# A change to a kernel

A Trainium2 kernel in raw Bass. Each change is traced through the code before it is run; then its result is given, and at the end why.

## The inputs

From the reference program:

~~~python
kernel_name = 'mk_macaron_d1_jaxref_r8_c6a4de'
~~~

The reference program's inputs, by name, type and shape:

~~~text
L0_attn_x: float32 [8, 1024, 128]
L0_attn_Wq: float32 [128, 128]
L0_attn_Wk: float32 [128, 128]
L0_attn_Wv: float32 [128, 128]
L0_attn_Wo: float32 [128, 128]
L0_attn_bo: float32 [128]
L0_ffn_Wg: float32 [8, 128, 512]
L0_ffn_Wu: float32 [8, 128, 512]
L0_ffn_Wd: float32 [8, 512, 128]
~~~

## The kernel

This version passes the check below. Parts that the changes do not touch are left out, as marked.

~~~python
from collections import defaultdict
from contextlib import ExitStack
import concourse.bass as bass
from concourse import mybir
P = 128
F32 = mybir.dt.float32
F16 = mybir.dt.float16
I32 = mybir.dt.int32
ALU = mybir.AluOpType
ACT = mybir.ActivationFunctionType
AX = mybir.AxisListType
LN_EPS = 1e-5
# ... lines 13 to 18 stand in the diff
PACE = 10
ATT_STEP = 102
NORM_LEAD = 18
SPARE = 680
def macaron_program(nc, x_d, wq_d, wk_d, wv_d, wo_d, bo_d, wg_d, wu_d, wd_d, out_d):
    B, L, E = x_d.shape
    X, _, FF = wg_d.shape
    D = E // HEADS
    T = 512
    TT = T // P
    BB = L // T
    NB = B * BB
# ... lines 31 to 37 stand in the diff
    seg_of = {fb: s for s, fb in enumerate(segs)}
    NS = len(segs)
    NU = NS * NC
    assert B == 8 and len(seg_of) == 2 * NB
    pe_at, act_at, dve_at, pool_at, sp_at = (defaultdict(list) for _ in range(5))
    load, pair, held = defaultdict(int), {}, {}
    def room(t, n):
        share = {t: min(n, SPARE - load[t])}
        if share[t] < min(n, 192):
            return None
        while sum(share.values()) < n:
            t += 1
            share[t] = min(n - sum(share.values()), SPARE)
            if load[t] + share[t] > SPARE:
                return None
        return share
    def vector(t, kind, i, n, two=False):
        while True:
            share = room(t, n)
            if share and not (two and any(pair.get(u) == "pool" for u in share)):
# ... lines 58 to 66 left out
    def gpsimd(t, kind, i, units):
        while any(t + k in pair for k in range(units)):
            t += 1
        pair.update({t + k: "pool" for k in range(units)})
        pool_at[t].append((kind, i))
        return t + units
    def take(t, kind, i, then=None):
        while t in held or t + 1 in held or (then and room(t + 1, T + 64) is None):
            t += 1
        held[t] = held[t + 1] = (kind, i)
        pe_at[t].append((kind, i))
        if then:
            vector(t + 1, then, i, T + 64)
        return t
    normed = {"": 0, "att_": 0}
    def layer_norm(t, i, of):
        t = vector(t, of + "stats", i, SPARE)
        t = vector(t, of + "aggr", i, SPARE // 2)
        pool_at[t].append((of + "rstd", i))
        t = vector(t + 2, of + "shift", i, 64)
        t = max(t, normed[of])
        for j in range(TT):
            act_at[t + j].append((of + "norm", TT * i + j))
        act_at[t + TT].append((of + "hi", i))
        t = vector(t + TT + 1, of + "lo", i, T + 64)
# ... lines 92 to 111 stand in the diff
        act_at[t + 1].append(("watt_copy", i))
        if w != "o":
            t = vector(t + 2, "watt_max", i, SPARE)
            t = take(t + 1, "watt_spread", i, "watt_scale")
            act_at[t + 3].append(("watt_hi", i))
            vector(t + 4, "watt_lo", i, 256)
    def att_head(b, at):
        for j, a in enumerate(blocks_of(b)):
            t = layer_norm(max(at + 8 * j, NC * (seg_of[1, a] + 1) + LAG + 4), a, "att_")
            gpsimd(t, "x_bias", a, 1)
            t = take(t + 3, "proj_k", a)
            act_at[t + 1].append(("k_evac", a))
            t = take(t + 2, "proj_q", a)
            act_at[t + 1].append(("q_evac", a))
            t = take(t + 2, "proj_v", a)
            act_at[t + 1].append(("v_evac", a))
        t += 2
        while (t - LAG + 4) % NC < 8 or any(load[t + k] or act_at[t + k] for k in range(1, 4)):
            t += 1
        act_at[t].append(("exp", b))
        load.update({t + k: SPARE for k in range(1, 4)})
# ... lines 133 to 145 left out
    def att_rounds(b, stored, t, before, rounds):
# ... lines 147 to 154 left out
        for d in range(D):
# ... lines 156 to 160 left out
            sp_at[max(v - 6, stored)].append(("k_rep", r))
            sp_at[max(v - 6, stored)].append(("q_rep", r))
# ... lines 163 to 170 left out
        for a in blocks_of(b):
            t = take(t + 1, "wo", a, "att_resid")
        assert t + 2 <= NC * seg_of[2, b * BB] - NORM_LEAD
        return t, u
    exp_at, heads, ends = [], [], (0, 0)
    for b in range(B + 1):
        if b < B:
            heads.append(att_head(b, NC + LAG + 4 + ATT_STEP * b))
        if b:
            ends = att_rounds(b - 1, *heads[b - 1], *ends)
    FIRST, LAST = -1, NU + LAG + 8
# ... lines 182 to 188 stand in the diff
        down_in[max(later[n + LAG], max(down_in, default=0))].append(n)
# ... lines 190 to 196 stand in the diff
        def sb(name, shape, dt=F32):
            return ctx.enter_context(nc.sbuf_tensor(name, shape, dt))
        wg_hi, wg_lo = sb("wg_hi", [P, NC * P], F16), sb("wg_lo", [P, NC * P], F16)
        wu_hi, wu_lo = sb("wu_hi", [P, NC * P], F16), sb("wu_lo", [P, NC * P], F16)
        wd_hi, wd_lo = sb("wd_hi", [P, NC * P], F16), sb("wd_lo", [P, NC * P], F16)
        x_tok = sb("x_tok", [P, NB * TT, E])
        n_raw = NC * P
# ... lines 204 to 206 left out
        arena = sb("arena", [P, max(3 * n_raw, sum(n for _, n in names))])
        raw_g, raw_u, raw_d = (arena[:, i * n_raw:(i + 1) * n_raw] for i in range(3))
# ... lines 209 to 216 left out
        silu_sb = sb("silu_sb", [P, 3, T])
        NH = 8
        h_hi, h_lo = sb("h_hi", [P, NH, T], F16), sb("h_lo", [P, NH, T], F16)
        down_sb = sb("down_sb", [P, T])
        NX = 2
        xn, xa = sb("xn", [P, NX, 2, T], F16), sb("xa", [P, BB, 2, T], F16)
        xn_hi, xn_lo, xa_hi, xa_lo = xn[:, :, 0, :], xn[:, :, 1, :], xa[:, :, 0, :], xa[:, :, 1, :]
        xn_tok = sb("xn_tok", [P, 2, T])
        half_tok = sb("half_tok", [P, 4, 2, T], F16)
        stats = sb("stats", [P, 4, TT, 6])
        mean_var = sb("mean_var", [P, 4, TT, 2])
        var_eps, rstd = sb("var_eps", [P, 4, TT]), sb("rstd", [P, 4, TT])
# ... lines 229 to 235 stand in the diff
        watt_lo = [sb(f"w{w}_lo", [P, P], F16) for w in "qkv"]
# ... lines 237 to 249 stand in the diff
        rep_d = nc.dram_tensor("rep_scratch", (B, 2, P, L), F32, kind="Internal").ap()
        term_d = nc.dram_tensor("term_scratch", (B, D, P, P), F32, kind="Internal").ap()
        rden_d = nc.dram_tensor("rden_scratch", (B, HEADS, L), F32, kind="Internal").ap()
        sems = {}
        def sem(name):
            if name not in sems:
                sems[name] = ctx.enter_context(nc.semaphore(name))
            return sems[name]
        x_rows = x_d.rearrange("b l e -> (b l) e")
        out_rows = out_d.rearrange("b l e -> (b l) e")
        def block_rows(rows, blk):
            return rows[blk * T:(blk + 1) * T, :].rearrange("(t p) e -> p t e", p=P)
        def x_block(blk):
            return x_tok[:, blk * TT:(blk + 1) * TT, :]
        def x_flat(blk):
# ... lines 265 to 270 stand in the diff
        @block.sync
        def _(sp):
# ... lines 273 to 288 stand in the diff
            sp.dma_start(bo_all[:, :], bo_d.rearrange("(a e) -> a e", a=1).to_broadcast([P, E])).then_inc(sem("bo_in"), 16)
            for blk in range(2, NB):
                load_x(blk)
            for n in range(FIRST, LAST):
                for kind, i in sp_at[n]:
                    if kind == "T":
                        sp.wait_ge(sem("lo"), i + 1)
                        if i >= NX:
                            sp.wait_ge(sem("up"), NC * (i - NX + 1))
                        sp.dma_start_transpose(xn[:, i % NX, :, :].rearrange("p h (t q) -> p (h t) q", q=P),
                                               half_tok[:, i % 2, :, :].rearrange("p h n -> p (h n)")
                                               ).then_inc(sem(f"xn_T{i % NX}"), 16)
                    elif kind == "att_T":
                        sp.wait_ge(sem("att_lo"), i + 1)
                        if i >= BB:
                            sp.wait_ge(sem("proj_v"), i - BB + 1)
                        sp.dma_start_transpose(xa[:, i % BB, :, :].rearrange("p h (t q) -> p (h t) q", q=P),
                                               half_tok[:, 2 + i % 2, :, :].rearrange("p h n -> p (h n)")
                                               ).then_inc(sem(f"xa_T{i % BB}"), 16)
                    elif kind == "store_k":
                        sp.wait_ge(sem("phi_k"), BB * (i + 1))
                        sp.dma_start(rep_d[i, 0, :, :], ka).then_inc(sem("store_k"), 16)
                    elif kind == "store_q":
                        sp.wait_ge(sem("phi_q"), BB * (i + 1))
                        sp.dma_start(rep_d[i, 1, :, :], qa).then_inc(sem("store_q"), 16)
                    elif kind == "k_rep":
                        b, d = divmod(i, D)
                        sp.wait_ge(sem("store_k"), 16 * (b + 1))
                        if i >= NR:
                            sp.wait_ge(sem("k_v"), BB * (i - NR + 1))
                        src = rep_d[b, 0, :, :].rearrange("(h d) t -> h d t", d=D)[:, d:d + 1, :]
                        sp.dma_start(ring("k_rep", i), src.to_broadcast([HEADS, D, L])).then_inc(sem(f"k_rep{i % NR}"), 16)
                    elif kind == "q_rep":
                        b, d = divmod(i, D)
                        sp.wait_ge(sem("store_q"), 16 * (b + 1))
                        if i >= NR:
                            sp.wait_ge(sem("q_state"), BB * (i - NR + 1))
                        src = rep_d[b, 1, :, :].rearrange("(h d) t -> h d t", d=D)[:, d:d + 1, :]
                        sp.dma_start(ring("q_rep", i), src.to_broadcast([HEADS, D, L])).then_inc(sem(f"q_rep{i % NR}"), 16)
                    elif kind == "den_store":
                        sp.wait_ge(sem("q_z"), BB * (i + 1))
                        sp.dma_start(term_d[i, :, :, :].rearrange("c p t -> p c t"), ql.rearrange("p (c t) -> p c t", c=D)).then_inc(sem("den_store"), 16)
                    elif kind == "den_load":
                        sp.wait_ge(sem("den_store"), 16 * (i + 1))
                        if i:
                            sp.wait_ge(sem("att_out"), BB * i)
                        sp.dma_start(rden, term_d[i, :, :, :].rearrange("c (h d) t -> (c h) (d t)", d=D)
                                     ).then_inc(sem("den_load"), 16)
                    elif kind == "rden_store":
                        sp.wait_ge(sem("recip"), i + 1)
                        sp.dma_start(rden_d[i, :, :].rearrange("h (c t) -> c h t", c=D), den_all[:, :]
                                     ).then_inc(sem("rden_store"), 16)
                    elif kind == "rden_load":
                        sp.wait_ge(sem("rden_store"), 16 * (i + 1))
# ... lines 343 to 349 stand in the diff
        @block.tensor
        def _(pe):
            def take_turn(kind, i):
                before = turn[kind, i] - 1
                if before >= 0:
                    was, k = turns[before]
                    pe.wait_ge(sem(consumer[was]), k + 1)
# ... lines 357 to 363 stand in the diff
                    made = pe.transpose(misc_ps[:, cols(t, P)], xn_tok[:, 0, cols(t, P)], ident[:, :])
                made.then_inc(sem("norm_T"), 1)
            def gate(n):
                s, c = divmod(n, NC)
                i, bank = s % NX, gate_ps[n % NG]
                if n == 0:
                    pe.wait_ge(sem("lo"), 1)
# ... lines 371 to 377 stand in the diff
                pe.matmul(bank[:, :], wg_hi[:, cols(c, P)], xn_lo[:, i, :], start=False, stop=False)
                pe.matmul(bank[:, :], wg_lo[:, cols(c, P)], xn_hi[:, i, :], start=False, stop=True).then_inc(sem("gate"), 1)
            def up(n):
# ... lines 381 to 387 stand in the diff
                pe.matmul(bank[:, :], wu_hi[:, cols(c, P)], xn_lo[:, i, :], start=False, stop=False)
                pe.matmul(bank[:, :], wu_lo[:, cols(c, P)], xn_hi[:, i, :], start=False, stop=True).then_inc(sem("up"), 1)
            def down(n):
                s, c = divmod(n, NC)
# ... lines 392 to 403 stand in the diff
                pe.matmul(misc_ps[:, :], watt_hi[w][:, :], xa_lo[:, j, :], start=False, stop=False)
# ... lines 405 to 414 stand in the diff
                if 0 <= n < NU:
# ... lines 416 to 425 stand in the diff
                            made = pe.transpose(misc_ps[:, cols(t, P)], down_sb[:, cols(t, P)], ident[:, :])
                        made.then_inc(sem("out_T"), 1)
                    elif kind == "proj_k":
                        pe.wait_ge(sem(f"xa_T{i % BB}"), 16 * (i // BB + 1))
                        pe.wait_ge(sem("watt_lo"), 2)
# ... lines 431 to 440 left out
                    elif kind == "wo":
# ... lines 442 to 444 left out
                        for t in range(TT):
                            made = pe.matmul(misc_ps[:, cols(t, P)], num[:, cols(i % BB * TT + t, P)], watt_t[3][:, :],
                                             start=True, stop=True)
                        made.then_inc(sem("wo"), 1)
                    elif kind == "watt_T":
                        pe.wait_ge(sem(f"watt_in{i}"), 16)
                        take_turn(kind, i)
                        pe.transpose(misc_ps[:, 0:P], watt_raw[i][:, :], ident[:, :]).then_inc(sem("watt_T"), 1)
# ... lines 453 to 486 stand in the diff
            for t in range(TT):
                norm(0, t, 0, "norm")
            act.wait_ge(sem("norm_T"), 1)
            act.activation(xn_hi[:, 0, :], misc_ps[:, :], ACT.Copy).then_inc(sem("hi"), 1)
            weight_high("g", wg_hi, raw_g, G, 0)
# ... lines 492 to 504 stand in the diff
                    elif kind == "wu_hi":
                        weight_high("u", wu_hi, raw_u, U, i)
                    elif kind == "wd_hi":
                        weight_high("d", wd_hi, raw_d, DN, i)
                    elif kind == "norm":
                        k, t = divmod(i, TT)
                        if t == 0:
                            act.wait_ge(sem("shift"), k + 1)
                            act.wait_ge(sem("lo"), k)
                        norm(segs[k][1], t, k % 2, "norm")
                    elif kind == "hi":
# ... lines 516 to 518 left out
                        act.activation(half_tok[:, i % 2, 0, :], xn_tok[:, 0, :], ACT.Copy).then_inc(sem("hi"), 1)
# ... lines 520 to 526 left out
                    elif kind == "att_hi":
# ... lines 528 to 530 left out
                        act.activation(half_tok[:, 2 + i % 2, 0, :], xn_tok[:, 1, :], ACT.Copy).then_inc(sem("att_hi"), 1)
                    elif kind == "k_evac":
# ... lines 533 to 539 left out
                        act.activation(kl[:, cols(j)], misc_ps[:, :], ACT.Relu, scale=unscale[K]).then_inc(sem("k_evac"), 1)
                    elif kind == "q_evac":
# ... lines 542 to 547 left out
                        act.activation(ql[:, cols(j)], misc_ps[:, :], ACT.Relu, scale=unscale[Q]).then_inc(sem("q_evac"), 1)
# ... lines 549 to 560 left out
                    elif kind == "watt_copy":
                        act.wait_ge(sem("watt_T"), i + 1)
                        act.activation(watt_t[i][:, :], misc_ps[:, 0:P], ACT.Copy).then_inc(sem("watt_copy"), 1)
                    elif kind == "watt_hi":
                        act.wait_ge(sem("watt_scale"), i + 1)
                        act.activation(watt_hi[i][:, :], watt_t[i][:, :], ACT.Copy, scale=scale[Q + i]
                                       ).then_inc(sem("watt_hi"), 1)
        @block.vector
        def _(dve):
            def norm_stats(blk, k, out):
                for t in range(TT):
                    made = dve.bn_stats(stats[:, k, t, :], x_tok[:, blk * TT + t, :])
                made.then_inc(sem(out), 1)
            def norm_aggr(k, done, value, out):
                dve.wait_ge(sem(done), value)
                for t in range(TT):
                    made = dve.bn_aggr(mean_var[:, k, t, :], stats[:, k, t, :])
                made.then_inc(sem("mean_var"), 1)
                chain["mean_var"] += 1
                dve.wait_ge(sem("mean_var"), chain["mean_var"])
                dve.tensor_scalar(var_eps[:, k, :], mean_var[:, k, :, 1], LN_EPS, None, ALU.add).then_inc(sem(out), 1)
            def norm_shift(k, done, value, out):
# ... lines 583 to 626 stand in the diff
                dve.tensor_tensor(h_lo[:, n % NH, :], up_ps[n % NUP][:, :], h_hi[:, n % NH, :], ALU.subtract
                                  ).then_inc(sem("h_lo"), 1)
            chain = {"scale": 0, "mean_var": 0}
            dve.wait_ge(sem("x_in0"), 16)
# ... lines 631 to 681 stand in the diff
                            dve.wait_ge(sem(f"x_in{blk}"), 16)
                        else:
                            dve.wait_ge(sem("att_resid"), blk + 1)
                        norm_stats(blk, i % 2, "stats")
                    elif kind == "aggr":
                        norm_aggr(i % 2, "stats", i + 1, "var_eps")
                    elif kind == "shift":
                        norm_shift(i % 2, "rstd", i + 1, "shift")
                    elif kind == "lo":
                        dve.wait_ge(sem("hi"), i + 1)
# ... lines 692 to 703 stand in the diff
                    elif kind == "att_shift":
                        norm_shift(2 + i % 2, "att_rstd", i + 1, "att_shift")
                    elif kind == "att_lo":
                        dve.wait_ge(sem("att_hi"), i + 1)
                        dve.tensor_tensor(half_tok[:, 2 + i % 2, 1, :], xn_tok[:, 1, :], half_tok[:, 2 + i % 2, 0, :],
                                          ALU.subtract).then_inc(sem("att_lo"), 1)
                    elif kind == "phi_k":
                        dve.wait_ge(sem("exp_k"), i // BB + 1)
                        j = i % BB
                        dve.scalar_tensor_tensor(ka[:, cols(j)], ka[:, cols(j)], 1.0, kl[:, cols(j)], ALU.min, ALU.add
                                                 ).then_inc(sem("phi_k"), 1)
                    elif kind == "phi_q":
                        dve.wait_ge(sem("exp_q"), i // BB + 1)
                        j = i % BB
                        dve.scalar_tensor_tensor(qa[:, cols(j)], qa[:, cols(j)], 1.0, ql[:, cols(j)], ALU.min, ALU.add
                                                 ).then_inc(sem("phi_q"), 1)
                    elif kind == "z_scan":
# ... lines 721 to 724 left out
                        first = kl[:, j * T - 1:j * T] if j else 0.0
                        dve.tensor_tensor_scan(kl[:, cols(j)], ka[:, cols(j)], ka[:, cols(j)], first, ALU.add, ALU.bypass
                                               ).then_inc(sem("z_scan"), 1)
                    elif kind == "kv_scan":
# ... lines 729 to 733 left out
                        first = buf[:, j * T - 1:j * T] if j else 0.0
# ... lines 735 to 753 left out
                    elif kind == "recip":
# ... lines 755 to 757 left out
                        dve.reciprocal(den_all[:, :], den_all[:, :]).then_inc(sem("recip"), 1)
                    elif kind == "att_out":
# ... lines 760 to 762 left out
                        dve.tensor_tensor(num[:, cols(j)], num[:, cols(j)], rden[:, cols(j)], ALU.mult
                                          ).then_inc(sem("att_out"), 1)
                    elif kind == "att_resid":
                        dve.wait_ge(sem("wo"), i + 1)
                        dve.wait_ge(sem("x_bias"), i + 1)
                        dve.tensor_tensor(x_flat(i), misc_ps[:, :], x_flat(i), ALU.add).then_inc(sem("att_resid"), 1)
                    elif kind == "watt_max":
                        dve.wait_ge(sem("watt_copy"), i + 1)
                        dve.tensor_reduce(amax_row[Q + i], watt_t[i][:, :], AX.X, ALU.max, apply_absolute_value=True
                                          ).then_inc(sem("watt_row"), 1)
                        dve.wait_ge(sem("watt_row"), i + 1)
# ... lines 774 to 785 stand in the diff
                                                 ALU.mult, ALU.subtract).then_inc(sem("watt_lo"), 1)
                if 0 <= n - 1 < NU:
                    low(n - 1)
        @block.gpsimd
        def _(pool):
# ... lines 791 to 796 stand in the diff
            pool.wait_ge(sem("pool_zero"), 1)
            pool.affine_select(out=ident[:, :], in_=ident[:, :], compare_op=ALU.not_equal, fill=1.0,
                               base=0, pattern=[[-1, P]], channel_multiplier=1).then_inc(sem("pool_const"), 1)
            pool.wait_ge(sem("pool_half"), 1)
# ... lines 801 to 807 stand in the diff
                    elif kind == "x_bias":
                        if i == 0:
                            pool.wait_ge(sem("bo_in"), 16)
                        pool.wait_ge(sem("att_norm"), TT * (i + 1))
                        bias = bo_all[:, :].rearrange("p (a e) -> p a e", a=1).to_broadcast([P, TT, E])
                        pool.tensor_tensor(x_block(i), x_block(i), bias, ALU.add).then_inc(sem("x_bias"), 1)
                    elif kind == "q_z":
# ... lines 815 to 817 left out
                        pool.tensor_tensor(ql[:, cols(j)], qa[:, cols(j)], kl[:, cols(j)], ALU.mult).then_inc(sem("q_z"), 1)
                    elif kind == "k_v":
# ... lines 820 to 826 left out
                        for j in range(BB):
                            pool.tensor_tensor(ring("kv", i)[:, cols(j)], ring("k_rep", i)[:, cols(j)],
                                               v_T[:, cols(b % 2 * BB + j)],
                                               ALU.mult).then_inc(sem("k_v"), 1)
# ... lines 831 to 839 left out
def kernel(**inputs):
# ... lines 841 to 846 left out
    for name in _INS:
        a = _np.ascontiguousarray(inputs[name])
        arrays[f"in_{name}"] = a
        args.append(nc.dram_tensor(f"in_{name}", a.shape, _mybir.dt.from_np(a.dtype), kind="ExternalInput").ap())
# ... lines 851 to 855 left out
~~~

## The check

Each version is built for the chip and then run in the instruction-level simulator with its race detector on. The run must end, and the outputs must be finite and agree with the reference within bounds. A version can fail by a data race, a semaphore race, a deadlock, NaN or inf, wrong values, a read of memory that it has not written, or a refusal by the build. The simulator fills memory that was never written with NaN and refuses most reads of bytes that still belong to an earlier tile. The race detector takes semaphore waits and drains, with what follows from them, as order. Queue order serves between TensorE's matmuls and transposes, except in the row-tile case below; on another engine it does not order a compute instruction's write after an earlier compute instruction's read, whatever the distance. It also counts as data races, when nothing orders them, two engines on one PSUM bank and 32-partition quadrant, reads included; two matmuls from different row tiles of one tiling mode into one bank and quadrant; and two Pool instructions in which different Q7 cores both read or both write the same 16 partitions, the cores being counted from each operand's start partition. A wait on an engine's compute instruction covers its earlier compute instructions. Most reads of SBUF or PSUM bytes last written under another tensor's name are refused, padding included.

## Change 1, to the kernel above

~~~diff
--- before.py
+++ after.py
@@ -13,6 +13,7 @@
 ATT_EPS = 1e-5
 HEADS = 16
 W_EXP = 4
+MIN_EXP = 40
 H_EXP = 2 * (7 + W_EXP + 1) - 15
 EXP_MASK = 0x7F800000
 LAG = 4
@@ -31,7 +32,15 @@
     SL = FF // P
     NC = X * SL
     NP = 4
+    NU_A = NC // NP
     assert E == P and BB == 2 and FF % P == 0 and L % T == 0 and X % NP == 0
+    MAXIMA = [(0, "w_scale", 1), (0, "w_max", (0, 1)), (1, "w_max", (0, 2)), (2, "w_max", (0, 3)),
+              (3, "w_max", (1, 1)), (4, "w_max", (1, 2)), (5, "w_max", (1, 3)), (5, "w_diag", 2), (6, "w_scale", 2),
+              (8, "w_max", (2, 1)), (9, "w_max", (2, 2)), (10, "w_max", (2, 3)), (10, "w_diag", 3), (11, "w_scale", 3),
+              (14, "h_scales", 0)]
+    SPREADS = [(-1, 1), (5, 2), (10, 3)]
+    LATE = {("d", 0): 1, ("g", 2): 6, ("u", 2): 7, ("d", 2): 11}
+    VECTOR_LOW = {("d", 0): 2, ("g", 2): 7, ("u", 2): 7}
     order = [(1, 0), (1, 1), (1, 2), (1, 3), (2, 0), (1, 4), (2, 1), (1, 5), (2, 2), (1, 6), (1, 7)]
     order += [(2, b) for b in range(3, B)]
     segs = [(f, b * BB + j) for f, b in order for j in range(BB)]
@@ -92,20 +101,32 @@
         sp_at[t].append((of + "T", i))
         normed[of] = t
         return t + 1
-    for x in range(1, X):
-        for w, lead in (("g", -1), ("u", 0), ("d", 5)):
-            act_at[SL * (x - 1) + lead].append(("w" + w + "_hi", x))
-            t = SL * (x - 1) + lead + 1
-            load[t] += SPARE
-            dve_at[t].append(("w" + w + "_lo", x))
+    for x in range(X):
+        for w, lead in (("g", -4), ("u", -3), ("d", 1)):
+            t = LATE.get((w, x), SL * x + lead)
+            if x or w == "d":
+                act_at[t].append(("w" + w + "_hi", x))
+                if (w, x) in VECTOR_LOW:
+                    dve_at[VECTOR_LOW[w, x]].append(("w" + w + "_lo", x))
+                    load[VECTOR_LOW[w, x]] += SPARE
+                else:
+                    pool_at[t].append(("w" + w + "_lo", x))
+    for t, kind, i in MAXIMA:
+        dve_at[t].append((kind, i))
+        load[t] += SPARE
+    for t, i in SPREADS:
+        held[t] = held[t + 1] = ("spread", i)
+        pe_at[t].append(("spread", i))
     def blocks_of(b):
         return range(b * BB, (b + 1) * BB)
     for s, (f, blk) in enumerate(segs):
         if s:
             layer_norm(NC * s - NORM_LEAD, s, "")
-        t = take(NC * (s + 1) + LAG + 1, "out_T", s, "resid")
+        if s == 0:
+            take(NU_A + LAG + 1, "out_T", 0, "resid")
+        t = take(NC * (s + 1) + LAG + 1, "out_T", s + 1, "resid")
         if f == 2:
-            sp_at[t + 2].append(("out", s))
+            sp_at[t + 2].append(("out", s + 1))
     t = NC // 2
     for i, w in enumerate("qkvo"):
         t = take(t + 2, "watt_T", i)
@@ -182,7 +203,7 @@
     down_in = defaultdict(list)
     later = {}
     for n in range(NU):
-        later[n + LAG] = n + LAG + (n % NC == 0)
+        later[n + LAG] = n + LAG + (n % NC == 0 or n == NU_A)
     for t in exp_at:
         later.update({t - 3: t + 1, t - 2: t + 1, t - 1: t + 2, t: t + 2})
     for n in range(NU):
@@ -190,7 +211,7 @@
     consumer = {"norm_T": "lo", "out_T": "resid", "proj_k": "k_evac", "proj_q": "q_evac",
                 "proj_v": "v_evac", "wo": "att_resid", "watt_T": "watt_copy",
                 "watt_spread": "watt_scale", "spread": "w_scale"}
-    turns = [("norm_T", 0), ("spread", 0), ("spread", 1), ("spread", 2)]
+    turns = [("norm_T", 0), ("spread", 0)]
     turns += [held[t] for t in sorted(held) if held.get(t - 1) != held[t]]
     turn = {use: i for i, use in enumerate(turns)}
     with ExitStack() as ctx:
@@ -229,7 +250,7 @@
         shift = sb("shift", [P, 4, TT])
         minus_half = sb("minus_half", [P, TT])
         ident, ones = sb("ident", [P, P]), sb("ones", [P, P])
-        max_diag = sb("max_diag", [P, P])
+        max_diag = sb("max_diag", [P, 2, P])
         watt_raw = [sb(f"w{w}_raw", [P, P]) for w in "qkvo"]
         watt_t = [sb(f"w{w}_T", [P, P]) for w in "qkvo"]
         watt_hi = [sb(f"w{w}_hi", [P, P], F16) for w in "qkv"]
@@ -237,13 +258,21 @@
         bo_all = sb("bo_all", [P, P])
         den_all = sb("den_all", [P, HEADS * L // P])
         warm = sb("warm", [P, TT])
-        amax_part = sb("amax_part", [P, 3, NP])
-        scal = sb("scal", [P, 40])
+        scal = sb("scal", [P, 64])
+        amax_part = sb("amax_part", [P, 3, NP - 1])
         def col(i):
             return scal[:, i:i + 1]
-        amax_row, amax_all, pow2, scale, unscale = ([col(6 * k + i) for i in range(6)] for k in range(5))
-        h_scale, gu_unscale, out_scale = col(30), col(31), col(32)
-        G, U, DN, Q, K, V = range(6)
+        def cells(j, k, m=1):
+            return scal[:, 9 * j + k:9 * j + k + m]
+        amax_row, amax_all, pow2, scale, unscale = ([cells(j, k) for k in range(9)] for j in range(5))
+        G, U, DN, Q, K, V = (0, 2), (1, 3), (4, 5), 6, 7, 8
+        h_first, h_scale, gu_unscale = [col(45), col(46)], [col(47), col(48)], [col(49), col(50)]
+        out_scale, out_rec = [col(51), col(52), col(53)], col(54)
+        def group(n):
+            return int(n % NC >= NU_A)
+        raw_of = (raw_g, raw_u, raw_d)
+        def piece(w, i):
+            return raw_of[w][:, i * n_raw // NP:(i + 1) * n_raw // NP]
         psum = [ctx.enter_context(nc.psum_tensor(f"bank{i}", [P, T], F32)) for i in range(8)]
         NG, NUP = 3, 3
         gate_ps, up_ps, down_ps, misc_ps = psum[0:3], psum[3:6], psum[6], psum[7]
@@ -265,6 +294,13 @@
             return x_block(blk).rearrange("p t e -> p (t e)")
         def cols(j, n=T):
             return slice(j * n, (j + 1) * n)
+        def by_vector(w, x):
+            return x == 0 and w != "d" or (w, x) in VECTOR_LOW
+        def low_of(w, x):
+            return sem(f"w{w}_lo" if by_vector(w, x) else f"w{w}_lo_pool")
+        def low_count(w, x):
+            return sum(by_vector(w, y) == by_vector(w, x) for y in range(x + 1))
+        SPREAD = [(0, 2), (4, 1), (2, 2), (5, 1)]
         def added(r):
             return BB * (r // D * (D - 1) + r % D)
         block = ctx.enter_context(nc.Block())
@@ -273,16 +309,19 @@
             def load_x(blk):
                 sp.dma_start(x_block(blk), block_rows(x_rows, blk)).then_inc(sem(f"x_in{blk}"), 16)
             load_x(0)
-            step = n_raw // NP
-            for w, raw, src in (("g", raw_g, wg_d), ("u", raw_u, wu_d)):
-                for i in range(NP):
-                    sp.dma_start(raw[:, cols(i, step)].rearrange("p (x f) -> p x f", f=FF),
-                                 src[i * X // NP:(i + 1) * X // NP, :, :].rearrange("x e f -> e x f")
-                                 ).then_inc(sem(f"w{w}_in{i}"), 16)
-            for i in range(NP):
-                sp.dma_start(raw_d[:, cols(i, step)].rearrange("p (c e) -> p c e", e=E),
-                             wd_d[i * X // NP:(i + 1) * X // NP, :, :].rearrange("x (j p) e -> p (x j) e", p=P)
-                             ).then_inc(sem(f"wd_in{i}"), 16)
+            def load_w(w, i):
+                pair = slice(i * X // NP, (i + 1) * X // NP)
+                if w < 2:
+                    sp.dma_start(piece(w, i).rearrange("p (x f) -> p x f", f=FF),
+                                 (wg_d, wu_d)[w][pair, :, :].rearrange("x e f -> e x f")).then_inc(sem(f"w{w}_in{i}"), 16)
+                else:
+                    sp.dma_start(piece(w, i).rearrange("p (c e) -> p c e", e=E),
+                                 wd_d[pair, :, :].rearrange("x (j p) e -> p (x j) e", p=P)).then_inc(sem(f"w{w}_in{i}"), 16)
+            for w in range(3):
+                load_w(w, 0)
+            for w in range(3):
+                for i in range(1, NP):
+                    load_w(w, i)
             load_x(1)
             for i, src in enumerate((wq_d, wk_d, wv_d, wo_d)):
                 sp.dma_start(watt_raw[i][:, :], src).then_inc(sem(f"watt_in{i}"), 16)
@@ -343,7 +382,7 @@
                         src = rden_d[i, :, :].rearrange("h (a t) -> h a t", a=1)
                         sp.dma_start(rden, src.to_broadcast([HEADS, D, L])).then_inc(sem("rden_load"), 16)
                     elif kind == "out":
-                        blk = segs[i][1]
+                        blk = segs[i - 1][1]
                         sp.wait_ge(sem("resid"), i + 1)
                         sp.dma_start(block_rows(out_rows, blk), x_block(blk)).then_inc(sem("out"), 16)
             sp.wait_ge(sem("out"), 16 * NB)
@@ -357,7 +396,9 @@
             def spread(i):
                 pe.wait_ge(sem("w_diag"), i + 1)
                 take_turn("spread", i)
-                pe.matmul(misc_ps[:, 0:P], ones[:, :], max_diag[:, :], start=True, stop=True).then_inc(sem("spread"), 1)
+                for j in range(SPREAD[i][1]):
+                    made = pe.matmul(misc_ps[:, cols(j, P)], ones[:, :], max_diag[:, j, :], start=True, stop=True)
+                made.then_inc(sem("spread"), 1)
             def norm_T():
                 pe.wait_ge(sem("norm"), TT)
                 for t in range(TT):
@@ -371,7 +412,7 @@
                 elif c == 0:
                     pe.wait_ge(sem(f"xn_T{i}"), 16 * ((s - 1) // NX + 1 if i else s // NX))
                 if s == 0 and c % SL == 0:
-                    pe.wait_ge(sem("wg_lo"), c // SL + 1)
+                    pe.wait_ge(low_of("g", c // SL), low_count("g", c // SL))
                 if n >= NG:
                     pe.wait_ge(sem("silu"), n - NG + 1)
                 pe.matmul(bank[:, :], wg_hi[:, cols(c, P)], xn_hi[:, i, :], start=True, stop=False)
@@ -381,7 +422,7 @@
                 s, c = divmod(n, NC)
                 i, bank = s % NX, up_ps[n % NUP]
                 if s == 0 and c % SL == 0:
-                    pe.wait_ge(sem("wu_lo"), c // SL + 1)
+                    pe.wait_ge(low_of("u", c // SL), low_count("u", c // SL))
                 if n >= NUP:
                     pe.wait_ge(sem("h_lo"), n - NUP + 1)
                 pe.matmul(bank[:, :], wu_hi[:, cols(c, P)], xn_hi[:, i, :], start=True, stop=False)
@@ -392,12 +433,13 @@
                 i = n % NH
                 pe.wait_ge(sem("h_lo"), n + 1)
                 if s == 0 and c % SL == 0:
-                    pe.wait_ge(sem("wd_lo"), c // SL + 1)
-                if c == 0 and s:
-                    pe.wait_ge(sem("down_evac"), s)
-                pe.matmul(down_ps[:, :], wd_lo[:, cols(c, P)], h_hi[:, i, :], start=c == 0, stop=False)
+                    pe.wait_ge(low_of("d", c // SL), low_count("d", c // SL))
+                if n == NU_A or c == 0 and s:
+                    pe.wait_ge(sem("down_evac"), s + 1)
+                first, last = c == 0 or n == NU_A, c == NC - 1 or n == NU_A - 1
+                pe.matmul(down_ps[:, :], wd_lo[:, cols(c, P)], h_hi[:, i, :], start=first, stop=False)
                 pe.matmul(down_ps[:, :], wd_hi[:, cols(c, P)], h_hi[:, i, :], start=False, stop=False)
-                pe.matmul(down_ps[:, :], wd_hi[:, cols(c, P)], h_lo[:, i, :], start=False, stop=c == NC - 1
+                pe.matmul(down_ps[:, :], wd_hi[:, cols(c, P)], h_lo[:, i, :], start=False, stop=last
                           ).then_inc(sem("down"), 1)
             def project(w, j):
                 pe.matmul(misc_ps[:, :], watt_hi[w][:, :], xa_hi[:, j, :], start=True, stop=False)
@@ -405,10 +447,9 @@
                 return pe.matmul(misc_ps[:, :], watt_lo[w][:, :], xa_hi[:, j, :], start=False, stop=True)
             pe.wait_ge(sem("pool_const"), 1)
             norm_T()
-            spread(G)
+            spread(0)
             for n in range(NG):
                 gate(n)
-            spread(U)
             for n in range(FIRST, LAST):
                 if NG <= n < NU:
                     gate(n)
@@ -416,10 +457,10 @@
                     up(n)
                 for i in down_in[n]:
                     down(i)
-                if n == 0:
-                    spread(DN)
                 for kind, i in pe_at[n]:
-                    if kind == "out_T":
+                    if kind == "spread":
+                        spread(i)
+                    elif kind == "out_T":
                         pe.wait_ge(sem("down_evac"), i + 1)
                         take_turn(kind, i)
                         for t in range(TT):
@@ -453,34 +494,35 @@
                     elif kind == "watt_spread":
                         pe.wait_ge(sem("watt_diag"), i + 1)
                         take_turn(kind, i)
-                        pe.matmul(misc_ps[:, 0:P], ones[:, :], max_diag[:, :], start=True, stop=True
+                        pe.matmul(misc_ps[:, 0:P], ones[:, :], max_diag[:, 0, :], start=True, stop=True
                                   ).then_inc(sem("watt_spread"), 1)
         @block.scalar
         def _(act):
             def norm(blk, t, k, out):
                 act.activation(xn_tok[:, k // 2, cols(t, P)], x_tok[:, blk * TT + t, :], ACT.Identity,
                                bias=shift[:, k, t:t + 1], scale=rstd[:, k, t:t + 1]).then_inc(sem(out), 1)
-            def weight_high(w, hi, raw, k, x):
-                if x == 0:
-                    act.wait_ge(sem("w_scale"), k + 1)
-                act.activation(hi[:, cols(x, FF)], raw[:, cols(x, FF)], ACT.Copy, scale=scale[k]).then_inc(sem(f"w{w}_hi"), 1)
+            def weight_high(w, hi, raw, of, x):
+                late = int(x >= X // NP)
+                act.wait_ge(sem("w_scale"), (1, 3)[late] if w != "d" else (2, 4)[late])
+                act.activation(hi[:, cols(x, FF)], raw[:, cols(x, FF)], ACT.Copy, scale=scale[of[late]]
+                               ).then_inc(sem(f"w{w}_hi"), 1)
             def silu(n):
                 act.wait_ge(sem("gate"), n + 1)
                 if n >= 3:
                     act.wait_ge(sem("h"), n - 2)
-                act.activation(silu_sb[:, n % 3, :], gate_ps[n % NG][:, :], ACT.Silu, scale=unscale[G]).then_inc(sem("silu"), 1)
+                act.activation(silu_sb[:, n % 3, :], gate_ps[n % NG][:, :], ACT.Silu, scale=unscale[G[group(n)]]
+                               ).then_inc(sem("silu"), 1)
             def high(n):
                 act.wait_ge(sem("h"), n + 1)
                 if n >= NH:
                     act.wait_ge(sem("down"), n - NH + 1)
                 act.activation(h_hi[:, n % NH, :], up_ps[n % NUP][:, :], ACT.Copy).then_inc(sem("h_hi"), 1)
-            def down_evac(s):
-                act.wait_ge(sem("down"), NC * (s + 1))
-                if s:
-                    act.wait_ge(sem("out_T"), s)
-                else:
-                    act.wait_ge(sem("out_scale"), 1)
-                act.activation(down_sb[:, :], down_ps[:, :], ACT.Copy, scale=out_scale).then_inc(sem("down_evac"), 1)
+            def down_evac(e):
+                act.wait_ge(sem("down"), NC * e if e else NU_A)
+                if e:
+                    act.wait_ge(sem("out_T"), e)
+                act.wait_ge(sem("out_scale"), min(e + 1, 3))
+                act.activation(down_sb[:, :], down_ps[:, :], ACT.Copy, scale=out_scale[min(e, 2)]).then_inc(sem("down_evac"), 1)
             act.wait_ge(sem("pool_half"), 1)
             act.activation(warm[:, :], minus_half[:, :], ACT.Silu)
             act.wait_ge(sem("shift"), 1)
@@ -492,13 +534,13 @@
             weight_high("u", wu_hi, raw_u, U, 0)
             for n in range(FIRST, LAST):
                 if n >= NC + LAG and (n - LAG) % NC == 0:
-                    down_evac((n - LAG) // NC - 1)
+                    down_evac((n - LAG) // NC)
+                elif n == NU_A + LAG:
+                    down_evac(0)
                 if 0 <= n < NU:
                     silu(n)
                 if 0 <= n - 1 < NU:
                     high(n - 1)
-                if n == 2:
-                    weight_high("d", wd_hi, raw_d, DN, 0)
                 for kind, i in act_at[n]:
                     if kind == "wg_hi":
                         weight_high("g", wg_hi, raw_g, G, i)
@@ -583,44 +625,60 @@
                 dve.wait_ge(sem(done), value)
                 dve.scalar_tensor_tensor(shift[:, k, :], mean_var[:, k, :, 0], -1.0, rstd[:, k, :], ALU.mult, ALU.mult
                                          ).then_inc(sem(out), 1)
-            def piece_max(w, raw, k, i):
+            def piece_max(w, i, to):
                 dve.wait_ge(sem(f"w{w}_in{i}"), 16)
-                step = n_raw // NP
-                dve.tensor_reduce(amax_part[:, k, i:i + 1], raw[:, cols(i, step)], AX.X, ALU.max,
-                                  apply_absolute_value=True).then_inc(sem(f"w{w}_max"), 1)
-            def whole_max(w, k):
-                dve.wait_ge(sem(f"w{w}_max"), NP)
-                dve.tensor_reduce(amax_row[k], amax_part[:, k, :], AX.X, ALU.max).then_inc(sem("w_row"), 1)
-            def diagonal(k):
-                dve.wait_ge(sem("w_row"), k + 1)
-                if k:
-                    dve.wait_ge(sem("spread"), k)
-                dve.tensor_scalar(max_diag[:, :], ident[:, :], amax_row[k], None, ALU.mult).then_inc(sem("w_diag"), 1)
-            def take_scale(k, out):
-                made = dve.tensor_reduce(amax_all[k], misc_ps[:, 0:P], AX.X, ALU.max)
+                dve.tensor_reduce(to, piece(w, i), AX.X, ALU.max, apply_absolute_value=True).then_inc(sem("w_max"), 1)
+            def diagonal(i):
+                k, m = SPREAD[i]
+                dve.wait_ge(sem("w_max"), (2, 3, 9, 12)[i])
+                if i > 1:
+                    parts = amax_part[:, 0:2, :] if m == 2 else amax_part[:, 2:3, :]
+                    dve.tensor_reduce(cells(0, k, m), parts, AX.X, ALU.max).then_inc(sem("w_row"), 1)
+                    dve.wait_ge(sem("w_row"), i - 1)
+                if i:
+                    dve.wait_ge(sem("spread"), i)
+                for j in range(m):
+                    made = dve.tensor_scalar(max_diag[:, j, :], ident[:, :], amax_row[k + j], None, ALU.mult)
+                made.then_inc(sem("w_diag"), 1)
+            def take_scale(k, m, out):
+                made = dve.tensor_reduce(cells(1, k, m), misc_ps[:, 0:m * P].rearrange("p (m q) -> p m q", q=P), AX.X, ALU.max)
                 made.then_inc(sem("scale_step"), 1)
                 chain["scale"] += 1
                 dve.wait_ge(sem("scale_step"), chain["scale"])
-                dve.tensor_scalar(pow2[k].bitcast(I32), amax_all[k].bitcast(I32), EXP_MASK, None, ALU.bitwise_and
+                dve.tensor_scalar(cells(2, k, m).bitcast(I32), cells(1, k, m).bitcast(I32), EXP_MASK, None, ALU.bitwise_and
                                   ).then_inc(sem("scale_step"), 1)
                 chain["scale"] += 1
                 dve.wait_ge(sem("scale_step"), chain["scale"])
-                dve.tensor_scalar(unscale[k], pow2[k], 2.0 ** -60, 2.0 ** -W_EXP, ALU.max, ALU.mult
+                dve.tensor_scalar(cells(4, k, m), cells(2, k, m), 2.0 ** -MIN_EXP, 2.0 ** -W_EXP, ALU.max, ALU.mult
                                   ).then_inc(sem("scale_step"), 1)
                 chain["scale"] += 1
                 dve.wait_ge(sem("scale_step"), chain["scale"])
-                dve.reciprocal(scale[k], unscale[k]).then_inc(sem(out), 1)
-            def weight_scale(k):
-                dve.wait_ge(sem("spread"), k + 1)
-                take_scale(k, "w_scale")
-            def weight_low(w, hi, lo, raw, k, x):
+                dve.reciprocal(cells(3, k, m), cells(4, k, m)).then_inc(sem(out), 1)
+            def weight_scale(i):
+                dve.wait_ge(sem("spread"), i + 1)
+                take_scale(*SPREAD[i], "w_scale")
+            def group_scales(z):
+                dve.wait_ge(sem("w_scale"), 1 + 2 * z)
+                dve.tensor_scalar(h_first[z], scale[G[z]], 2.0 ** -H_EXP, None, ALU.mult)
+                dve.tensor_scalar(gu_unscale[z], unscale[G[z]], unscale[U[z]], 0.5 * 2.0 ** H_EXP, ALU.mult, ALU.mult
+                                  ).then_inc(sem("h_first"), 1)
+            def group_out(z):
+                dve.wait_ge(sem("w_scale"), 2 + 2 * z)
+                dve.wait_ge(sem("h_first"), z + 1)
+                dve.tensor_tensor(out_scale[z], gu_unscale[z], unscale[DN[z]], ALU.mult).then_inc(sem("out_scale"), 1)
+            def weight_low(w, hi, lo, raw, of, x):
                 dve.wait_ge(sem(f"w{w}_hi"), x + 1)
-                dve.scalar_tensor_tensor(lo[:, cols(x, FF)], raw[:, cols(x, FF)], scale[k], hi[:, cols(x, FF)],
-                                         ALU.mult, ALU.subtract).then_inc(sem(f"w{w}_lo"), 1)
+                dve.scalar_tensor_tensor(lo[:, cols(x, FF)], raw[:, cols(x, FF)], scale[of[x >= X // NP]], hi[:, cols(x, FF)],
+                                         ALU.mult, ALU.subtract).then_inc(low_of(w, x), 1)
             def h(n):
                 dve.wait_ge(sem("silu"), n + 1)
                 dve.wait_ge(sem("up"), n + 1)
-                dve.scalar_tensor_tensor(up_ps[n % NUP][:, :], silu_sb[:, n % 3, :], h_scale, up_ps[n % NUP][:, :],
+                if n == 0 or n == NU_A:
+                    dve.wait_ge(sem("h_first"), group(n) + 1)
+                elif n == NC:
+                    dve.wait_ge(sem("h_scales"), 1)
+                dve.scalar_tensor_tensor(up_ps[n % NUP][:, :], silu_sb[:, n % 3, :], (h_scale if n >= NC else h_first)[group(n)],
+                                         up_ps[n % NUP][:, :],
                                          ALU.mult, ALU.mult).then_inc(sem("h"), 1)
             def low(n):
                 dve.wait_ge(sem("h_hi"), n + 1)
@@ -631,51 +689,48 @@
             norm_stats(0, 0, "stats")
             norm_aggr(0, "stats", 1, "var_eps")
             norm_shift(0, "rstd", 1, "shift")
-            for i in range(NP):
-                piece_max("g", raw_g, G, i)
-            whole_max("g", G)
+            for w in range(2):
+                piece_max(w, 0, amax_row[w])
+            dve.wait_ge(sem("pool_const"), 1)
+            diagonal(0)
             dve.wait_ge(sem("hi"), 1)
             dve.tensor_tensor(xn_lo[:, 0, :], misc_ps[:, :], xn_hi[:, 0, :], ALU.subtract).then_inc(sem("lo"), 1)
-            dve.wait_ge(sem("pool_const"), 1)
-            diagonal(G)
-            piece_max("u", raw_u, U, 0)
-            weight_scale(G)
-            piece_max("u", raw_u, U, 1)
+            weight_scale(0)
+            group_scales(0)
             weight_low("g", wg_hi, wg_lo, raw_g, G, 0)
-            piece_max("u", raw_u, U, 2)
-            piece_max("u", raw_u, U, 3)
-            whole_max("u", U)
-            diagonal(U)
-            piece_max("d", raw_d, DN, 0)
-            weight_scale(U)
-            dve.tensor_scalar(h_scale, scale[G], 2.0 ** -H_EXP, None, ALU.mult).then_inc(sem("h_scale"), 1)
-            dve.wait_ge(sem("w_scale"), 2)
-            dve.tensor_scalar(gu_unscale, unscale[G], unscale[U], 0.5 * 2.0 ** H_EXP, ALU.mult, ALU.mult
-                              ).then_inc(sem("gu_unscale"), 1)
+            piece_max(2, 0, amax_row[DN[0]])
+            diagonal(1)
             weight_low("u", wu_hi, wu_lo, raw_u, U, 0)
-            for i in range(1, NP):
-                piece_max("d", raw_d, DN, i)
-            whole_max("d", DN)
-            diagonal(DN)
-            dve.wait_ge(sem("h_scale"), 1)
             for n in range(FIRST, LAST):
                 if 0 <= n < NU:
                     h(n)
-                if n == 1:
-                    weight_scale(DN)
-                elif n == 2:
-                    dve.wait_ge(sem("w_scale"), 3)
-                    dve.wait_ge(sem("gu_unscale"), 1)
-                    dve.tensor_tensor(out_scale, gu_unscale, unscale[DN], ALU.mult).then_inc(sem("out_scale"), 1)
-                elif n == 3:
-                    weight_low("d", wd_hi, wd_lo, raw_d, DN, 0)
                 for kind, i in dve_at[n]:
-                    if kind == "wg_lo":
+                    if kind == "w_max":
+                        w, j = i
+                        piece_max(w, j, amax_part[:, w, j - 1:j])
+                    elif kind == "wg_lo":
                         weight_low("g", wg_hi, wg_lo, raw_g, G, i)
                     elif kind == "wu_lo":
                         weight_low("u", wu_hi, wu_lo, raw_u, U, i)
                     elif kind == "wd_lo":
                         weight_low("d", wd_hi, wd_lo, raw_d, DN, i)
+                    elif kind == "w_diag":
+                        diagonal(i)
+                    elif kind == "w_scale":
+                        weight_scale(i)
+                        if i == 2:
+                            group_scales(1)
+                        else:
+                            group_out(i // 2)
+                    elif kind == "h_scales":
+                        dve.wait_ge(sem("out_scale"), 2)
+                        dve.tensor_tensor(out_scale[2], out_scale[0], out_scale[1], ALU.max).then_inc(sem("out_scale"), 1)
+                        dve.wait_ge(sem("out_scale"), 3)
+                        dve.reciprocal(out_rec, out_scale[2]).then_inc(sem("out_rec"), 1)
+                        dve.wait_ge(sem("out_rec"), 1)
+                        for z in range(2):
+                            made = dve.tensor_scalar(h_scale[z], out_scale[z], out_rec, h_first[z], ALU.mult, ALU.mult)
+                        made.then_inc(sem("h_scales"), 1)
                     elif kind == "stats":
                         f, blk = segs[i]
                         if f == 1:
@@ -692,12 +747,12 @@
                         dve.tensor_tensor(half_tok[:, i % 2, 1, :], xn_tok[:, 0, :], half_tok[:, i % 2, 0, :], ALU.subtract
                                           ).then_inc(sem("lo"), 1)
                     elif kind == "resid":
-                        blk = segs[i][1]
+                        blk = segs[max(i - 1, 0)][1]
                         dve.wait_ge(sem("out_T"), i + 1)
                         dve.tensor_tensor(x_flat(blk), misc_ps[:, :], x_flat(blk), ALU.add
                                           ).then_inc(sem("resid"), 1)
                     elif kind == "att_stats":
-                        dve.wait_ge(sem("resid"), seg_of[1, i] + 1)
+                        dve.wait_ge(sem("resid"), seg_of[1, i] + 2)
                         norm_stats(i, 2 + i % 2, "att_stats")
                     elif kind == "att_aggr":
                         norm_aggr(2 + i % 2, "att_stats", i + 1, "att_var_eps")
@@ -774,12 +829,12 @@
                         if i:
                             dve.wait_ge(sem("watt_spread"), i)
                         else:
-                            dve.wait_ge(sem("spread"), 3)
-                        dve.tensor_scalar(max_diag[:, :], ident[:, :], amax_row[Q + i], None, ALU.mult
+                            dve.wait_ge(sem("spread"), 4)
+                        dve.tensor_scalar(max_diag[:, 0, :], ident[:, :], amax_row[Q + i], None, ALU.mult
                                           ).then_inc(sem("watt_diag"), 1)
                     elif kind == "watt_scale":
                         dve.wait_ge(sem("watt_spread"), i + 1)
-                        take_scale(Q + i, "watt_scale")
+                        take_scale(Q + i, 1, "watt_scale")
                     elif kind == "watt_lo":
                         dve.wait_ge(sem("watt_hi"), i + 1)
                         dve.scalar_tensor_tensor(watt_lo[i][:, :], watt_t[i][:, :], scale[Q + i], watt_hi[i][:, :],
@@ -791,6 +846,14 @@
             def row_pow(k, done, value, out):
                 pool.wait_ge(sem(done), value)
                 pool.tensor_tensor(rstd[:, k, :], var_eps[:, k, :], minus_half[:, :], ALU.pow).then_inc(sem(out), 1)
+            def weight_low(w, hi, lo, raw, of, x):
+                pool.wait_ge(sem(f"w{w}_hi"), x + 1)
+                scaled = raw[:, cols(x, FF)]
+                pool.tensor_scalar(scaled, scaled, scale[of[x >= X // NP]], None, ALU.mult).then_inc(sem("w_scaled"), 1)
+                chain["scaled"] += 1
+                pool.wait_ge(sem("w_scaled"), chain["scaled"])
+                pool.tensor_tensor(lo[:, cols(x, FF)], scaled, hi[:, cols(x, FF)], ALU.subtract).then_inc(low_of(w, x), 1)
+            chain = {"scaled": 0}
             pool.memset(ident[:, :], 0.0).then_inc(sem("pool_zero"), 1)
             pool.memset(ones[:, :], 1.0)
             pool.memset(minus_half[:, :], -0.5).then_inc(sem("pool_half"), 1)
@@ -801,7 +864,13 @@
             row_pow(0, "var_eps", 1, "rstd")
             for n in range(FIRST, LAST):
                 for kind, i in pool_at[n]:
-                    if kind == "rstd":
+                    if kind == "wg_lo":
+                        weight_low("g", wg_hi, wg_lo, raw_g, G, i)
+                    elif kind == "wu_lo":
+                        weight_low("u", wu_hi, wu_lo, raw_u, U, i)
+                    elif kind == "wd_lo":
+                        weight_low("d", wd_hi, wd_lo, raw_d, DN, i)
+                    elif kind == "rstd":
                         row_pow(i % 2, "var_eps", i + 1, "rstd")
                     elif kind == "att_rstd":
                         row_pow(2 + i % 2, "att_var_eps", i + 1, "att_rstd")
~~~

### Trace

1. The hunks in order.
 - Constants: `MIN_EXP`.
 - Host tables: `NU_A`, `MAXIMA`, `SPREADS`, `LATE`, `VECTOR_LOW`.
 - Placement of weight halves, maxima, spreads and one extra `out_T` 0; later indices become s+1.
 - `later` gains `n == NU_A`, and `turns` drops spreads 1 and 2 from its head.
 - `max_diag` becomes [P,2,P], `scal` 64 wide, `amax_part` [P,3,3]; columns are renumbered.
 - Helpers `by_vector`, `low_of`, `low_count`, `SPREAD`.
 - Sync loads piece 0 of each weight first; `out` uses `segs[i - 1]`.
 - PE: `spread`, the low waits, and `down` with a break at NU_A.
 - ACT: `weight_high`, `silu`, `down_evac(e)`.
 - DVE: maxima, diagonals, scales per group, `h`, `resid`, `att_stats`, `watt` diagonal.
 - Pool: an in-place `weight_low`.

2. Sizes. The table names experts up to 2 at steps 6, 7 and 11, which fits X=8, SL=4, NC=32, NU_A=8, with `X // NP` = 2 experts per piece. These sizes are inferred. Experts 0 and 1 are group 0, and n%32>=8 is group 1, so `group(n)` and `of[x >= X // NP]` agree.

3. Columns. `cells(j,k)` = 9j+k reaches 44; the others are 45 to 54, below 64. G=(0,2), U=(1,3), DN=(4,5). SPREAD pairs (0,2),(4,1),(2,2),(5,1) cover G0U0, DN0, G1U1, DN1. `parts` [P,2,3] reduces to [P,2], and [P,1,3] to [P,1]. The PSUM view [P,m,128] reduces to [P,m]. All are legal on VectorE, with one PSUM input. Growth is 608 bytes less 12; no total can be formed.

4. Is `w_max` counted right? Pre-loop g0 and u0 give 2, d0 gives 3. Steps 0 to 5 add six, giving 9, and steps 8 to 10 add three, giving 12. `(2, 3, 9, 12)[i]` matches. `w_row` is waited at i-1 = 1 and 2, one increment each. Closed.

5. `max_diag` reuse: diagonal i waits `spread` ≥ i. The attention diagonal waits `spread` ≥ 4, so the last of four spreads has been read. Closed.

6. Turns on `misc_ps`. Spread 0 waits `lo` ≥ 1. Held slots are (-1,0), (5,6), (10,11), giving spreads 1, 2, 3 with waits `w_scale` ≥ 1, 2, 3. `take(13, "out_T", 0, "resid")`: room(14) sees load 680 from `h_scales`, so t=14, held 14 and 15, resid at 15. Its predecessor is spread 3, so `w_scale` ≥ 4. Each `w_scale` increment follows the DVE read of the bank. The two matmuls of one spread both have start=True on disjoint columns; PSUM's flag clears bits and not data, as the Trainium skill's PSUM page says, and neither accumulates. Closed.

7. Start-up cycle? DVE: diagonal 0, wait `hi`, `lo`, weight_scale 0 (needs `spread` 1; PE needs `w_diag` 1 and `lo` 1, both earlier). Then g low (ACT needs `w_scale` 1), d0 max, diagonal 1 (needs `spread` 1), u low. PE runs gates 0 to 2 after `wg_lo` 1, then spread 1 at -1. DVE step 0 takes scale 1 and `group_out(0)`. ACT step 1 `wd_hi` 0 waits `w_scale` 2: reached. DVE step 2 makes the d low for expert 0. down(0) at PE step 5 waits `wd_lo` 1. No cycle.

8. Middle trips. PE step 5 runs gate 5, up 5, downs 0 and 1, then spread 2, needing DVE step 5's diagonal after h(5); h(5) needs up(5), already issued. DVE step 6 gives `w_scale` 3. ACT 6 and 7 do g and u expert 2; DVE 7 lows them. PE gate(8) waits `wg_lo` ≥ 2, since experts 0 and 2 are by_vector. DVE step 7 needs only ACT step 7 and PE step 7 work. Step 10 spread 3 has the same form, `w_scale` 4 comes at DVE 11, ACT 11 does d expert 2, Pool low 11. down(8) at PE 13 waits `wd_lo_pool` ≥ 2 (experts 1 and 2). Counts for later experts follow the order of steps, which rises with x for every weight on ACT and on Pool. Closed.

9. Pool `weight_low` overwrites `raw` in place. Who else reads it? ACT's high part: Pool waits `w*_hi` ≥ x+1. The DVE maxima: ACT waited for `w_scale` 1, 2, 3 or 4, and those follow every maximum of that group. DVE lows touch other experts' columns. The second Pool op waits `w_scaled`. Its operands are all SBUF from partition 0, so each Q7 core keeps its own partitions. Closed.

10. Does the arena's later use come after Pool's accesses? PE waits `low_of` for every expert by gate(28), up(28), down(28). `proj_k` is placed at step 40 or later, and its evacuation waits on PE. Those waits carry the Pool and DVE lows with them. Lines 533-539 are left out; an added wait there is not visible.

11. `down_evac`. e=0 at ACT 12 waits `down` ≥ 8 (down 7 is at PE 11) and `out_scale` ≥ 1. down(8), moved to 13 by `n == NU_A`, waits `down_evac` ≥ 1, then start=True. For s=1, c=0 it waits `down_evac` ≥ 2, which is e=1's. e waits `out_T` ≥ e before rewriting `down_sb`. Last: e=NS at NU+LAG, within LAST. No cycle with ring NH=8: high(16) at step 17 needs down 8 at step 13.

12. Scales. `h_first[z]` times up, times `out_scale[z]`, restores the true product. For n>=NC both groups share one bank; h is multiplied by out_scale[z]/max and the evacuation uses `out_scale[2]`, the max. The ratio is at most 1, so fp16 does not overflow, and powers of two keep it exact. Evacuation e=1 uses index 1 after `out_scale` ≥ 2; e=2 on uses 2 after ≥ 3. Smallest product: 2^-132 · 2^8 = 2^-124, reciprocal finite. Reads of `h_first` are behind waits 1 and 2, and `h_scale` behind `h_scales` at n=32, made at DVE 14. The intermediate results `out_scale` 3 and `out_rec` 1 are waited. Correct.

13. Residual. Indices 0 and 1 both add to segment 0's block. `resid` 1 waits `out_T` 2, and PE's turns put that after `resid` 0, so the same-engine read after write has a wait. `att_stats` waits seg+2, `out` waits i+1 with i=s+1: segment s is index s+1, right. NB stores still match `16 * NB`.

14. Normalisation for segment 1 starts at 14: step 14 is full and 15 has 104 spare (<192), so stats go to 16. Aggregation, shift, four norms, hi, lo and the transpose end at step 25, before gate(32). The watt work starts at step 18 or later, after diagonal 3 at 10 and scale 3 at 11.

15. No fault found. The riskiest access is Pool's in-place write of `raw`, closed by `pool.wait_ge(sem(f"w{w}_hi"), x + 1)` with ACT's `w_scale` wait behind it. What remains is left-out waits on the renamed counts. The forecast is a pass.

Verdict before the run: it passes the check (chance of passing: 86 in 100).

### Result

The version passed the check.

## Why change 1 passed

A near version deadlocked:

~~~text
DeadlockException: Deadlock detected!
simulate(): machine quiescent with 17 timeline(s) still parked — deadlock:
  core 0 I-13786: parked on SemWait { wait: SyncWait { sync_type: semaphore, id: 168, ant_name: Some("gate"), wait_mode: sem_ge_imm, wait_value: Some(10), wait_reg: None }, receive_overhead_ns: 4 }
  core 0 I-20844: parked on SemWait { wait: SyncWait { sync_type: semaphore, id: 137, ant_name: Some("up"), wait_mode: sem_ge_imm, wait_value: Some(9), wait_reg: None }, receive_overhead_ns: 11 }
[cut]
~~~

From that version to this one:

~~~diff
--- before.py
+++ after.py
@@ -41,5 +41,5 @@
     SPREADS = [(-1, 1), (5, 2), (10, 3)]
     LATE = {("d", 0): 1, ("g", 2): 6, ("u", 2): 7, ("d", 2): 11}
-    VECTOR_LOW = [("d", 0), ("g", 2), ("u", 2)]
+    VECTOR_LOW = {("d", 0): 2, ("g", 2): 7, ("u", 2): 7}
     order = [(1, 0), (1, 1), (1, 2), (1, 3), (2, 0), (1, 4), (2, 1), (1, 5), (2, 2), (1, 6), (1, 7)]
     order += [(2, b) for b in range(3, B)]
@@ -108,6 +108,6 @@
                 act_at[t].append(("w" + w + "_hi", x))
                 if (w, x) in VECTOR_LOW:
-                    dve_at[t + 1].append(("w" + w + "_lo", x))
-                    load[t + 1] += SPARE
+                    dve_at[VECTOR_LOW[w, x]].append(("w" + w + "_lo", x))
+                    load[VECTOR_LOW[w, x]] += SPARE
                 else:
                     pool_at[t].append(("w" + w + "_lo", x))
~~~

The easiest place to break was the low half of expert 2's up weights. `up(8)` is the first product that needs it: PE waits `low_of("u", 2)` for a count of 2, because experts 0 and 2 are by_vector. At each step DVE issues `h(n)` before its `dve_at[n]` entries, and `h(8)` waits `up` ≥ 9. The low half must therefore stand on DVE at step 7 or earlier.

`VECTOR_LOW = {("d", 0): 2, ("g", 2): 7, ("u", 2): 7}` puts it there. It can run at step 7 because ACT makes the high half at step 7 (`LATE`), after `silu(7)` and `high(6)`, which need nothing from `up(8)`.

The near version used `dve_at[t + 1]`. That gives 2 and 7 for the first two entries, unchanged, but 8 for ("u", 2). Then `h(8)` waits for `up(8)`, `up(8)` waits for the low half, and the low half is queued behind `h(8)`. The message fits: the wait `up` ≥ 9 is likely `h(8)`, and `gate` ≥ 10 is likely `silu(9)`, since PE stops before `gate(9)`. The part of the message shown does not include PE's wait.

The deciding rule comes from the code's waits plus the Trainium skill's statement that the VectorE queue is strict FIFO.

On a chip. No chip run of this version is shown, and a pass in the simulator leaves that open.

The trace in hindsight. The forecast was right. Step 8 decided it: "DVE 7 lows them" and "DVE step 7 needs only ACT step 7 and PE step 7 work" both recount correctly. It spelled out `gate(8)` but not `up(8)` behind `h(8)`, the tightest case, and step 15 named Pool's in-place write as the riskiest access instead. Step 2's sizes were inferred; the near version's `up` ≥ 9 agrees with expert 2 starting at n=8. Step 14 rested on placement lines partly left out, and steps 10 and 15 left open the unseen waits, those on the renamed counts among them; the pass settles both for the simulator only.

To carry over. When producers are moved into a stepped schedule, check for each one that its step on an in-order engine comes before the first entry there that waits on its consumer; here the low half needed by `up(8)` must precede `h(8)`, so a uniform `t + 1` was one step too late.
